# A change to a kernel

A Trainium2 kernel in raw Bass. Each change is traced through the code before it is run; then its result is given, and at the end why.

## The inputs

From the reference program:

~~~python
kernel_name = 'mk_seq_preln_d1_jaxref_r8_4fbdae'
_drawn_inputs = setup_inputs
def setup_inputs(seed: int=0):
    np.random.seed(seed)
    _w = jnp.asarray
    def _L0_attn_setup():
        import jax, jax.numpy as jnp
        import numpy as np
        DIM = 128
        NHEAD = 16
        HEAD_DIM = DIM // NHEAD
        def _rotate_half(t):
            h = t.shape[-1] // 2
            return jnp.concatenate([-t[..., h:], t[..., :h]], axis=-1)
        key = jax.random.key(seed)
        ks = jax.random.split(key, 5)
        B, N = (4, 256)
        return {'x': jax.random.normal(ks[0], (B, N, DIM), dtype=jnp.float32), 'qkv_w': jax.random.normal(ks[1], (3 * DIM, DIM), dtype=jnp.float32) * 0.02, 'qkv_b': jax.random.normal(ks[2], (3 * DIM,), dtype=jnp.float32) * 0.02, 'proj_w': jax.random.normal(ks[3], (DIM, DIM), dtype=jnp.float32) * 0.02, 'proj_b': jax.random.normal(ks[4], (DIM,), dtype=jnp.float32) * 0.02}
    _L0_attn_in = _L0_attn_setup()
    def _L0_ffn_setup():
        import jax, jax.numpy as jnp
        import numpy as np
        B, S, H, E = (2, 1024, 128, 8)
        SCALE = 0.5
        key = jax.random.key(seed)
        k1, k2 = jax.random.split(key)
        x = jax.random.normal(k1, (B, S, H), dtype=jnp.float32)
        gate_w = jax.random.normal(k2, (E, H), dtype=jnp.float32) * 0.02
        coeff = SCALE * (1.0 + 0.05 * jnp.arange(E, dtype=jnp.float32))
        expert_w = coeff[:, None, None] * jnp.eye(H, dtype=jnp.float32)
        return {'x': x, 'gate_w': gate_w, 'expert_w': expert_w}
    _L0_ffn_in = _L0_ffn_setup()
    _d = {'L0_attn_x': _L0_attn_in['x'], 'L0_attn_qkv_w': _L0_attn_in['qkv_w'], 'L0_attn_qkv_b': _L0_attn_in['qkv_b'], 'L0_attn_proj_w': _L0_attn_in['proj_w'], 'L0_attn_proj_b': _L0_attn_in['proj_b'], 'L0_ffn_gate_w': _L0_ffn_in['gate_w'], 'L0_ffn_expert_w': _L0_ffn_in['expert_w']}
    _x0 = _d['L0_attn_x']
    _d['L0_attn_x'] = jax.random.normal(jax.random.fold_in(jax.random.key(seed), 1), (4, 1024, 128), dtype=_x0.dtype)
    del _x0
    return _d
def setup_inputs(seed=0):
    import zlib
    import numpy as np
    out = dict(_drawn_inputs(seed))
    spreads = {}
    factors = {'L0_attn_qkv_w': 8.0, 'L0_attn_qkv_b': 8.0, 'L0_attn_proj_w': 8.0, 'L0_attn_proj_b': 2.721}
    for name, (base, spread) in spreads.items():
        noise = np.random.default_rng([zlib.crc32(name.encode()), seed]).standard_normal(out[name].shape)
        drawn = base * np.exp(spread * noise) if base else spread * noise
        out[name] = jnp.asarray(drawn.astype(out[name].dtype))
    for name, factor in factors.items():
        out[name] = (out[name] * factor).astype(out[name].dtype)
    return out
~~~

## The kernel

This version passes the check below. Parts that the changes do not touch are left out, as marked.

~~~python
import concourse.bass as bass
from concourse import mybir
from contextlib import ExitStack
P = 128
B, N, D = 4, 1024, 128
H, HD = 16, 8
E = 8
TILES = B * N // P
TPB = N // P
HALF = 512
UT = HALF // P
HEADS = B * H
SCALE = float(HD) ** -0.5
EPS = 1e-5
OR = HD + 1
CG = 32
Q_PARTS = [0, 1, 2, 0, 1, 0]
K_PARTS = [0, 0, 0, 1, 1, 2]
SPLITS = 3
SROWS = len(Q_PARTS) * HD
CROWS = SROWS + SPLITS
GROUPS_C = P // HD
HALF_R = HALF // GROUPS_C
BLOCK = N // GROUPS_C
QH = 4
QUADS = HEADS // QH
STEPS = 32
LAG_S = 8
LUMP = 4
S_OFF = STEPS + LAG_S
V_OFF = S_OFF + LUMP
T_DEN = V_OFF + STEPS + 3
T_MAX = STEPS + 1
SLOTS = 16
EV = E // 2
def layer_kernel(nc, x, qkv_w, qkv_b, proj_w, proj_b, gate_w, expert_w, ident_rot_c, cos_c, sin_c, rank_c, out, parts, heads_t, rden_t):
    f32, bf16 = mybir.dt.float32, mybir.dt.bfloat16
    ALU, ACT, AX = mybir.AluOpType, mybir.ActivationFunctionType, mybir.AxisListType
    ctx = ExitStack()
    with ctx:
        def sb(name, shape, dt=f32):
            return ctx.enter_context(nc.sbuf_tensor(name, shape, dt))
        def pb(name, shape, dt=f32):
            return ctx.enter_context(nc.psum_tensor(name, shape, dt))
        def sem(name):
            return ctx.enter_context(nc.semaphore(name))
        x_sb = sb("x_sb", [P, TILES, D])
        v_all = sb("v_all", [P, TILES, D])
        ident_rot = sb("ident_rot", [P, 2, P])
        ident = ident_rot[:, 0, :]
        ident_bf = sb("ident_bf", [P, P], bf16)
        cos_t = sb("cos_t", [P, N])
        sin_t = sb("sin_t", [P, N])
        w_nat = sb("w_nat", [P, 3, D])
        w_t = sb("w_t", [P, 5, P])
        b_cols = sb("b_cols", [P, 2])
# ... lines 57 to 71 left out
        rstd = sb("rstd", [P, TILES])
        xn = sb("xn", [P, 2, UT, D])
        xn_t = sb("xn_t", [P, 2, HALF])
        rc = sb("rc", [P, 2, 2, HALF])
        rope = sb("rope", [P, 2, HALF])
        res1 = sb("res1", [P, 2, HALF])
        split_sb = sb("split_sb", [P, 2, SPLITS, HALF], bf16)
        q_mx = sb("q_mx", [P, 4, N], bf16)
        k_mx = sb("k_mx", [P, 4, N], bf16)
        q_sc = sb("q_sc", [P, 4, N], bf16)
        k_sc = sb("k_sc", [P, 4, N], bf16)
        prob = sb("prob", [P, SLOTS, 2, HALF])
        v_ring = sb("v_ring", [P, 2, TPB, QH, CG])
        mx = sb("mx", [P, 2, QH, TPB, 2])
        mneg = sb("mneg", [P, 2, QH, TPB])
        mres = sb("mres", [P, 2, QH, TPB])
        zeros = sb("zeros", [P, QH, TPB])
        msp = sb("msp", [P, 2, QH, SPLITS, TPB], bf16)
        ms_t = sb("ms_t", [QH * SPLITS * TPB, 2, P], bf16)
        o_sb = sb("o_sb", [P, 2, HALF])
        den = sb("den", [QH * GROUPS_C, 2, BLOCK])
        rden = sb("rden", [QH * GROUPS_C, 2, BLOCK])
        a_raw, a_rden = rc[:, 0, :, :], rc[:, 1, :, :]
        a_t = rope
        x1 = res1[:, :, :].rearrange("p g (t d) -> p g t d", d=D)
        z = xn
# ... lines 98 to 112 left out
        ps_s = [pb(f"ps_s{i}", [P, 2 * HALF]) for i in range(2)]
        ps_o = pb("ps_o", [P, HALF])
# ... lines 115 to 127 left out
        s_nat, s_mx, s_neg, s_mh, s_mr, s_mm, s_msp = sem("max_scores_in_psum"), sem("max_taken"), sem("max_negated"), sem("max_high"), sem("max_residue"), sem("max_middle"), sem("max_split")
        s_mt_ps, s_mt_sb = sem("max_rows_in_psum"), sem("max_rows_in_sbuf")
        s_mrow = [sem("max_rows_placed_even"), sem("max_rows_placed_odd")]
        s_sc, s_exp, s_pv, s_vr, s_o = sem("scores_in_psum"), sem("exp_done"), sem("lump_done"), sem("v_ring_filled"), sem("half_in_sbuf")
        s_den, s_rd, s_rdst = sem("den_loaded"), sem("den_inverted"), sem("rden_stored")
        s_xb, s_den_last, s_rdst_last = sem("x_biased"), sem("last_den_loaded"), sem("last_rden_stored")
        t_at = [sem("attn_staged_even"), sem("attn_staged_odd")]
        t_an, t_y_ps = sem("attn_normalised"), sem("proj_in_psum")
        t_x1, t_bn, t_mv, t_std, t_rstd, t_z = sem("x1_made"), sem("t_bn_stats"), sem("t_mean_var"), sem("t_std"), sem("t_rstd"), sem("z_made")
        t_zt_ps, t_zt_sb, t_g_ps = sem("z_t_in_psum"), sem("z_t_in_sbuf"), sem("gate_in_psum")
        t_hit, t_best, t_rnk, t_brnk, t_oh = sem("best_hit"), sem("best_score"), sem("ranked"), sem("best_rank"), sem("onehot_made")
        t_x1z, t_e_ps, t_selV, t_selA = sem("x1_plus_z"), sem("experts_in_psum"), sem("selected_by_vector"), sem("selected_by_scalar")
        t_s4, t_s2, t_s1, t_out = sem("summed_to_4"), sem("summed_to_2"), sem("summed_to_1"), sem("out_made")
        s_ost = [sem("first_half_stored"), sem("second_half_stored")]
        s_out = sem("out_stored")
        out_t = out.rearrange("b (t p) d -> p (b t) d", p=P)
        block = ctx.enter_context(nc.Block())
        def at(t, off, base, it):
            q, u = divmod(t - off, STEPS)
            if isinstance(base, int) and not 0 <= base + q < QUADS:
                return None, 0, 0, 0
            return base + q, q % 2, it + q // 2, u
        def turns(eng, turn, peel=1):
            turn(0, 0, 2 * peel * STEPS)
            with eng.Fori(peel, QUADS // 2) as it:
                turn(it * 2, it, 2 * STEPS)
            turn(QUADS, QUADS // 2, T_DEN + 1)
        def sums_at(rows, g):
            return rows.rearrange("c (j n) -> c j n", j=H)[:, bass.ds((g % (H // QH)) * QH, QH), bass.ds((g // (H // QH)) * BLOCK, BLOCK)]
        def need(eng, semaphore, count):
            if not isinstance(count, int) or count > 0:
                eng.wait_ge(semaphore, count)
        UNITS = TILES // UT
        STATS = [(0, TPB), (TPB, TILES)]
        def units(eng, unit, peel=0):
            for n in range(2 * peel):
                unit(n, n % 2, 2)
            with eng.Fori(peel, UNITS // 2 - 1) as it:
                for g in range(2):
                    unit(it * 2 + g, g, 2)
            unit(UNITS - 2, 0, 1)
            unit(UNITS - 1, 1, 0)
        @block.sync
        def _(sp):
# ... lines 172 to 184 left out
            def park(f):
                for s in range(SPLITS):
                    for qk in range(2):
                        if s == 0:
                            sp.wait_ge(s_hi, f * 2 + qk + 1)
                        elif s == 1:
                            sp.wait_ge(s_mid, f * 2 + qk + 1)
                        else:
                            sp.wait_ge(s_lo, f * 2 + qk + 1)
                        sp.dma_start(parts[qk, :, s, :, bass.ds(f * HALF, HALF)], split_sb[:, qk, s, :]).then_inc(s_parts[qk], 16)
            def parked(units_done):
                for qk in range(2):
                    sp.wait_ge(s_parts[qk], 16 * SPLITS * (units_done + 1))
            def load_stacks(g, par, q_to, k_to, signal):
                for j in range(QH):
                    h = (g % (H // QH)) * QH + j
                    row, pair = 64 * (j % 2), par * 2 + j // 2
                    for s in range(SPLITS):
                        k = SPLITS - s
                        rows = slice(row + K_PARTS.index(s) * HD, row + (K_PARTS.index(s) + k) * HD)
                        col = bass.ds((g // (H // QH)) * N, N)
                        sp.dma_start(q_to[rows, pair, :], parts[0, bass.ds(h, 1), 0:k, :, col].rearrange("a s d n -> (a s d) n")).then_inc(signal, 16)
                        sp.dma_start(k_to[rows, pair, :], parts[1, bass.ds(h, 1), s, :, col].broadcast_to((k, HD, N))).then_inc(signal, 16)
            def store_half(g, half, k):
                sp.wait_ge(s_o, g * 2 + half + 1)
                for j in range(QH):
                    tok = ((g % (H // QH)) * QH + j) * (N // QH) + (g // (H // QH)) * BLOCK
                    sp.dma_start(heads_t[half * 8:(half + 1) * 8, :, bass.ds(tok, BLOCK)].rearrange("c o r -> o c r"),
                                 o_sb[j * CG:j * CG + OR, half, :].rearrange("o (c r) -> o c r", r=BLOCK)).then_inc(s_ost[half], 16)
            def feed(g, par, k, last=False):
                if not last:
                    need(sp, s_nat, g * STEPS * 2)
                    load_stacks(g + 1, 1 - par, q_mx, k_mx, s_mstack[1 - par])
                need(sp, s_sc, (g - 1) * STEPS)
                load_stacks(g, par, q_sc, k_sc, s_sstack[par])
                if not isinstance(g, int) or g > 0:
                    store_half(g - 1, 0, k)
                sp.wait_ge(s_mt_sb, g + 1)
                for j in range(QH):
                    row = 64 * (j % 2) + SROWS
                    for s in range(SPLITS):
                        src = (j * SPLITS + s) * TPB
                        sp.dma_start(q_sc[row + s:row + s + 1, par * 2 + j // 2, :].rearrange("a (t q) -> a t q", q=P),
                                     ms_t[src:src + TPB, par, :]).then_inc(s_mrow[par], 16)
                if not isinstance(g, int) or g > 0:
                    store_half(g - 1, 1, k)
            for f in range(2):
                park(f)
            parked(2)
# ... lines 234 to 242 left out
                    feed(it * 2 + g, g, it)
            for g in range(QUADS - 2, QUADS):
                feed(g, g % 2, 0, g == QUADS - 1)
            for half in range(2):
                store_half(QUADS - 1, half, 0)
            def stage(n, g):
                tok = bass.ds(n * HALF, HALF)
                sp.dma_start(a_raw[:, g, :], heads_t[:, 0:HD, tok]).then_inc(t_at[g], 16)
                sp.dma_start(a_rden[:, g, :], rden_t[:, tok].rearrange("c (a n) -> c a n", a=1).broadcast_to((GROUPS_C, HD, HALF))).then_inc(t_at[g], 16)
            sp.wait_ge(s_rdst, 16 * (QUADS - 1))
            for n in range(2):
                stage(n, n)
            for half in range(2):
                sp.wait_ge(s_ost[half], 16 * QH * QUADS)
            sp.dma_start(den[:, 1, :], sums_at(heads_t[:, HD, :], QUADS - 1)).then_inc(s_den_last, 16)
            sp.wait_ge(s_rd, QUADS)
            sp.dma_start(sums_at(rden_t, QUADS - 1), rden[:, 1, :]).then_inc(s_rdst_last, 16)
            sp.wait_ge(s_rdst_last, 16)
            def store(n, g, ahead):
                if ahead == 2:
                    sp.wait_ge(t_an, n + 1)
                    stage(n + 2, g)
                sp.wait_ge(t_out, n + 1)
                sp.dma_start(out_t[:, bass.ds(n * UT, UT), :], y_all[:, bass.ds(n * UT, UT), :]).then_inc(s_out, 16)
            units(sp, store)
            sp.wait_ge(s_out, 16 * UNITS)
        @block.gpsimd
        def _(pool):
            nc.gpsimd.memset(eps_c[:, :], EPS).then_inc(s_eps, 1)
            for qk in range(2):
                nc.gpsimd.memset(credit[:, qk:qk + 1], 0.0).then_inc(s_parts[qk], 16 * SPLITS)
            nc.gpsimd.memset(credit[:, 4:5], 0.0).then_inc(s_rope, 2)
            nc.gpsimd.memset(zeros[:, :, :], 0.0)
            nc.gpsimd.memset(v_ring[:, :, :, :, :], 1.0)
            nc.gpsimd.memset(k_sc[:, :, :], 1.0).then_inc(s_ones, 1)
            pool.wait_ge(s_wqkv, 48)
            nc.gpsimd.tensor_copy(ident_bf[:, :], ident).then_inc(s_idbf, 1)
            def residues(f, g, ahead):
                for qk in range(2):
                    pool.wait_ge(s_rc, f * 2 + qk + 1 + 2)
                    nc.gpsimd.tensor_tensor(rope[:, qk, :], rc[:, qk, 0, :], rc[:, qk, 1, :], ALU.add).then_inc(s_rope, 1)
                for qk in range(2):
                    pool.wait_ge(s_hi, f * 2 + qk + 1)
                    nc.gpsimd.tensor_tensor(res1[:, qk, :], rope[:, qk, :], split_sb[:, qk, 0, :], ALU.subtract).then_inc(s_res, 1)
                for qk in range(2):
                    pool.wait_ge(s_mid, f * 2 + qk + 1)
                    nc.gpsimd.tensor_tensor(split_sb[:, qk, 2, :], res1[:, qk, :], split_sb[:, qk, 1, :], ALU.subtract).then_inc(s_lo, 1)
            units(pool, residues)
            pool.wait_ge(s_v_sb, UNITS + 1)
            def values(g, p):
                need(pool, s_pv, (g - 1) * (STEPS // LUMP))
                nc.gpsimd.tensor_copy(v_ring[:, p, :, :, 0:HD], v_all[:, bass.ds((g // (H // QH)) * TPB, TPB), bass.ds((g % (H // QH)) * QH * HD, QH * HD)]
                                      .rearrange("p t (j d) -> p t j d", d=HD)).then_inc(s_vr, 1)
            def split_max(g, p):
                pool.wait_ge(s_neg, g + 1)
                need(pool, s_mt_ps, g - 1)
                nc.gpsimd.tensor_tensor(msp[:, p, :, 0, :], mneg[:, p, :, :], zeros[:, :, :], ALU.subtract).then_inc(s_mh, 1)
                pool.wait_ge(s_mh, g + 1)
                nc.gpsimd.tensor_tensor(mres[:, p, :, :], mneg[:, p, :, :], msp[:, p, :, 0, :], ALU.subtract).then_inc(s_mr, 1)
                pool.wait_ge(s_mr, g + 1)
                nc.gpsimd.tensor_tensor(msp[:, p, :, 1, :], mres[:, p, :, :], zeros[:, :, :], ALU.subtract).then_inc(s_mm, 1)
                pool.wait_ge(s_mm, g + 1)
                nc.gpsimd.tensor_tensor(msp[:, p, :, 2, :], mres[:, p, :, :], msp[:, p, :, 1, :], ALU.subtract).then_inc(s_msp, 1)
            def sums(g, p):
                for half in range(2):
                    pool.wait_ge(s_ost[half], 16 * QH * (g + 1))
                pool.dma_start(den[:, p, :], sums_at(heads_t[:, HD, :], g)).then_inc(s_den, 16)
                pool.wait_ge(s_rd, g + 1)
                pool.dma_start(sums_at(rden_t, g), rden[:, p, :]).then_inc(s_rdst, 16)
            def quad(g, p):
                values(g, p)
                split_max(g, p)
                if not isinstance(g, int) or g > 0:
                    sums(g - 1, 1 - p)
            quad(0, 0)
            pool.wait_ge(s_rows, 32)
            pool.wait_ge(s_xn, UNITS)
            nc.gpsimd.tensor_tensor(x_sb[:, :, :], x_sb[:, :, :], pb_row[:, :].rearrange("p (a d) -> p a d", a=1).broadcast_to((P, TILES, D)), ALU.add).then_inc(s_xb, 1)
            quad(1, 1)
            with pool.Fori(1, QUADS // 2) as it:
                for p in range(2):
                    quad(it * 2 + p, p)
            def normalise(n, g):
                pool.wait_ge(t_at[g], 32 * ((n - g) // 2 + 1))
                nc.gpsimd.tensor_tensor(a_t[:, g, :], a_raw[:, g, :], a_rden[:, g, :], ALU.mult).then_inc(t_an, 1)
            def combine(n, g, ahead):
                pool.wait_ge(t_z, n + 1)
                need(pool, t_out, n - 1)
                nc.gpsimd.tensor_tensor(x1z[:, g, :, :], x1[:, g, :, :], z[:, g, :, :], ALU.add).then_inc(t_x1z, 1)
                for t in range(UT):
                    c = n * UT + t + 1
                    pool.wait_ge(t_selV, c)
                    pool.wait_ge(t_selA, c)
                    nc.gpsimd.tensor_tensor(sel[:, t % 2, 0:4, :], sel[:, t % 2, 0:4, :], sel[:, t % 2, 4:8, :], ALU.add).then_inc(t_s4, 1)
                    pool.wait_ge(t_s4, c)
                    nc.gpsimd.tensor_tensor(sel2[:, g, t, :, :], sel[:, t % 2, 0:2, :], sel[:, t % 2, 2:4, :], ALU.add).then_inc(t_s2, 1)
                    if t == 0 and ahead == 2:
                        normalise(n + 2, g)
# ... lines 341 to 344 left out
        def _(act):
# ... lines 346 to 351 left out
            def xt_copy(f, g):
                act.wait_ge(s_xt_ps, f + 1)
                nc.scalar.activation(xn_t[:, g, :], ps_m[:, :], ACT.Copy).then_inc(s_xt_sb, 1)
            def high_middle(f, g, ahead):
                for qk in range(2):
                    act.wait_ge(s_rope, f * 2 + qk + 1 + 2)
                    act.wait_ge(s_parts[qk], 16 * SPLITS * (f + 1))
                    nc.scalar.activation(split_sb[:, qk, 0, :], rope[:, qk, :], ACT.Copy).then_inc(s_hi, 1)
                if ahead:
                    xt_copy(f + 1, 1 - g)
                for qk in range(2):
                    act.wait_ge(s_res, f * 2 + qk + 1)
                    nc.scalar.activation(split_sb[:, qk, 1, :], res1[:, qk, :], ACT.Copy).then_inc(s_mid, 1)
            xt_copy(0, 0)
            units(act, high_middle)
            def turn(base, it, steps):
                for t in range(steps):
                    g, par, k, u = at(t, S_OFF, base, it)
                    if g is not None:
                        if u % LUMP == 0:
                            need(act, s_pv, g * (STEPS // LUMP) + u // LUMP - SLOTS // LUMP + 1)
                        act.wait_ge(s_sc, g * STEPS + u + 1)
                        nc.scalar.activation(prob[:, u % SLOTS, :, :].rearrange("p a q -> p (a q)"), ps_s[u % 2][:, :], ACT.Exp, scale=SCALE).then_inc(s_exp, 1)
                    g, par, k, u = at(t, T_MAX, base, it)
                    if g is not None and u == 0:
                        act.wait_ge(s_mt_ps, g + 1)
                        need(act, s_mrow[par], 16 * SPLITS * QH * k)
                        nc.scalar.activation(ms_t[:, par, :], ps_mt, ACT.Copy).then_inc(s_mt_sb, 1)
                    g, par, k, u = at(t, V_OFF + 1, base, it)
                    if g is not None and u % (STEPS // 2) == STEPS // 2 - LUMP:
                        half = u // (STEPS // 2)
                        act.wait_ge(s_pv, (g * 2 + half + 1) * (STEPS // 2 // LUMP))
                        need(act, s_ost[half], 16 * QH * g)
                        nc.scalar.activation(o_sb[:, half, :], ps_o[:, :], ACT.Copy).then_inc(s_o, 1)
            turns(act, turn)
            def root(n, g):
                act.wait_ge(t_mv, n * UT + UT)
                nc.scalar.activation(stdt[:, g, :], mvt[:, g, :, 1], ACT.Sqrt, bias=eps_c[:, :]).then_inc(t_std, 1)
            def z_copy(n, g):
                act.wait_ge(t_zt_ps, n + 1)
                nc.scalar.activation(z_t[:, g, :], ps_m[:, :], ACT.Copy).then_inc(t_zt_sb, 1)
            def select(n, g, t):
                act.wait_ge(t_e_ps, n * UT + t + 1)
                act.wait_ge(t_oh, n + 1)
                need(act, t_s2, n * UT + t - 1)
                for e in range(EV, E):
                    ins = nc.scalar.activation(sel[:, t % 2, e, :], ps_s[t % 2][:, e * D:(e + 1) * D], ACT.Copy, scale=onehot[:, g, t, e:e + 1])
                ins.then_inc(t_selA, 1)
            def tail_unit(n, g, ahead):
                select(n, g, 0)
                select(n, g, 1)
                if ahead:
                    root(n + 1, 1 - g)
                select(n, g, 2)
                if ahead:
                    z_copy(n + 1, 1 - g)
                select(n, g, 3)
# ... lines 409 to 412 left out
        def _(dve):
# ... lines 414 to 435 left out
            def normalise(f, g):
                for t in range(UT):
                    c = f * UT + t
                    ins = nc.vector.tensor_scalar(xn[:, g, t, :], x_sb[:, bass.ds(c, 1), :].rearrange("p a d -> p (a d)"),
                                                  mv[:, bass.ds(c, 1), 0:1].rearrange("p a s -> p (a s)"), rstd[:, bass.ds(c, 1)], ALU.subtract, ALU.mult)
                ins.then_inc(s_xn, 1)
            def rotate(f, g, ahead):
                if ahead:
                    normalise(f + 1, 1 - g)
                for qk in range(2):
# ... lines 446 to 448 left out
                    for a, table in ((0, cos_t), (1, sin_t)):
# ... lines 450 to 453 left out
                        ins = nc.vector.scalar_tensor_tensor(to, src, b_qk[:, a, qk:qk + 1], tab, ALU.add, ALU.mult)
                    ins.then_inc(s_rc, 1)
                dve.wait_ge(s_v_ps, f + 1)
                nc.vector.tensor_tensor(v_all[:, bass.ds(f * UT, UT), :], ps_o[:, :].rearrange("p (t d) -> p t d", t=UT),
                                        vb_row[:, :].rearrange("p (a d) -> p a d", a=1).broadcast_to((P, UT, D)), ALU.add).then_inc(s_v_sb, 1)
            normalise(0, 0)
            units(dve, rotate)
            def invert(g, par):
                if isinstance(g, int) and g == QUADS - 1:
                    dve.wait_ge(s_den_last, 16)
                else:
                    dve.wait_ge(s_den, 16 * (g + 1))
                need(dve, s_rdst, 16 * (g - 1))
                nc.vector.reciprocal(rden[:, par, :], den[:, par, :]).then_inc(s_rd, 1)
            def turn(base, it, steps):
                for t in range(steps):
                    g, par, k, u = at(t, 0, base, it)
                    if g is not None:
                        if u == 0:
                            need(dve, s_neg, g - 1)
                        pair, half, tile = u % 2, u // 2 % 2, u // 4
                        for j in range(2):
                            dve.wait_ge(s_nat, (g * STEPS + u) * 2 + j + 1)
                            nc.vector.tensor_reduce(mx[:, par, pair * 2 + j, tile, half:half + 1], ps_nat[j][:, :], AX.X, ALU.max).then_inc(s_mx, 1)
                        if u == STEPS - 1:
                            dve.wait_ge(s_mx, (g + 1) * STEPS * 2)
                            need(dve, s_msp, g - 1)
                            nc.vector.tensor_reduce(mneg[:, par, :, :], mx[:, par, :, :, :], AX.X, ALU.max, negate=True).then_inc(s_neg, 1)
                    g, par, k, u = at(t, T_DEN, base, it)
                    if g is not None and u == 0 and not (isinstance(g, int) and g == QUADS - 1):
                        invert(g, par)
            turns(dve, turn, 2)
            def residual(n, g):
                dve.wait_ge(t_y_ps, n + 1)
                nc.vector.tensor_tensor(x1[:, g, :, :], ps_o[:, :].rearrange("p (t d) -> p t d", t=UT), x_sb[:, bass.ds(n * UT, UT), :], ALU.add).then_inc(t_x1, 1)
                dve.wait_ge(t_x1, n + 1)
                for t in range(UT):
                    nc.vector.bn_stats(bn6t[:, g, t, :], x1[:, g, t, :]).then_inc(t_bn, 1)
                dve.wait_ge(t_bn, n * UT + UT)
                nc.vector.memset(credit[:, 5:6], 0.0)
                for t in range(UT):
                    nc.vector.bn_aggr(mvt[:, g, t, :], bn6t[:, g, t, :]).then_inc(t_mv, 1)
            def second_norm(n, g):
                dve.wait_ge(t_std, n + 1)
                nc.vector.reciprocal(rstdt[:, g, :], stdt[:, g, :]).then_inc(t_rstd, 1)
                dve.wait_ge(t_rstd, n + 1)
                for t in range(UT):
                    ins = nc.vector.tensor_scalar(z[:, g, t, :], x1[:, g, t, :], mvt[:, g, t, 0:1], rstdt[:, g, t:t + 1], ALU.subtract, ALU.mult)
                ins.then_inc(t_z, 1)
# ... lines 503 to 515 left out
            def select(n, g, t):
                dve.wait_ge(t_e_ps, n * UT + t + 1)
                dve.wait_ge(t_oh, n + 1)
                need(dve, t_s2, n * UT + t - 1)
                nc.vector.tensor_tensor(sel[:, t % 2, 0:EV, :], ps_s[t % 2][:, 0:EV * D].rearrange("p (e d) -> p e d", d=D),
                                        onehot[:, g, t, 0:EV].rearrange("p (e a) -> p e a", a=1).broadcast_to((P, EV, D)), ALU.mult).then_inc(t_selV, 1)
            def finish(n, g):
                dve.wait_ge(t_s2, n * UT + UT)
                nc.vector.tensor_tensor(sel2[:, g, :, 0, :], sel2[:, g, :, 0, :], sel2[:, g, :, 1, :], ALU.add).then_inc(t_s1, 1)
                dve.wait_ge(t_s1, n + 1)
                dve.wait_ge(t_x1z, n + 1)
                nc.vector.tensor_tensor(y_all[:, bass.ds(n * UT, UT), :], sel2[:, g, :, 0, :], x1z[:, g, :, :], ALU.add).then_inc(t_out, 1)
# ... lines 528 to 549 left out
        def _(pe):
# ... lines 551 to 566 left out
            def tokens_t(f, g):
                pe.wait_ge(s_xn, f + 1)
                for t in range(UT):
                    ins = nc.tensor.transpose(ps_m[:, t * P:(t + 1) * P], xn[:, g, t, :], ident)
                ins.then_inc(s_xt_ps, 1)
# ... lines 572 to 592 left out
            def turn(base, it, steps):
                for t in range(steps):
                    g, par, k, u = at(t, 0, base, it)
                    if g is not None:
                        pair, half, tile = u % 2, u // 2 % 2, u // 4
                        if u == 0:
                            pe.wait_ge(s_mstack[par], 16 * 2 * SPLITS * QH * (k + 1))
                        for j in range(2):
                            need(pe, s_mx, (g * STEPS + u) * 2 + j - 1)
                            rows = slice(64 * j, 64 * j + SROWS)
                            mm(ps_nat[j][:, :], q_mx[rows, par * 2 + pair, tile * P:(tile + 1) * P], k_mx[rows, par * 2 + pair, half * HALF:(half + 1) * HALF],
                               start=True, stop=True).then_inc(s_nat, 1)
                    g, par, k, u = at(t, S_OFF, base, it)
                    if g is not None:
                        pair, tile, half = u % 2, u // 2 % TPB, u // (2 * TPB)
                        if u == 0:
                            pe.wait_ge(s_sstack[par], 16 * 2 * SPLITS * QH * (k + 1))
                            pe.wait_ge(s_mrow[par], 16 * SPLITS * QH * (k + 1))
                        need(pe, s_exp, g * STEPS + u - 1)
                        for j in range(2):
                            rows = slice(64 * j, 64 * j + CROWS)
                            ins = mm(ps_s[u % 2][:, j * HALF:(j + 1) * HALF], k_sc[rows, par * 2 + pair, tile * P:(tile + 1) * P],
                                     q_by_c[rows, par * 2 + pair, half * 8:(half + 1) * 8, :, :], start=True, stop=True)
                        ins.then_inc(s_sc, 1)
                    g, par, k, u = at(t, V_OFF, base, it)
                    if g is not None and u % LUMP == 0:
                        half = u // (STEPS // 2)
                        if u == 0:
                            pe.wait_ge(s_vr, g + 1)
                        if u % (STEPS // 2) == 0:
                            need(pe, s_o, g * 2 + half)
                        pe.wait_ge(s_exp, g * STEPS + u + LUMP)
                        for tile in (u // 2 % TPB, u // 2 % TPB + 1):
                            for j in range(QH):
                                ins = mm(ps_o[j * CG:(j + 1) * CG, :], v_ring[:, par, tile, j, :], prob[:, tile * 2 + j // 2, j % 2, :],
                                         start=tile == 0, stop=tile == TPB - 1)
                        ins.then_inc(s_pv, 1)
                    g, par, k, u = at(t, T_MAX, base, it)
                    if g is not None and u == 0:
                        pe.wait_ge(s_msp, g + 1)
                        need(pe, s_mt_sb, g)
                        nc.tensor.transpose(ps_mt, msp[:, par, :, :, :].rearrange("p j s t -> p (j s t)"), ident_bf[:, :]).then_inc(s_mt_ps, 1)
            turns(pe, turn)
            def attn_proj(n, g):
                pe.wait_ge(t_an, n + 1)
                for t in range(UT):
                    ins = mm(ps_o[:, t * P:(t + 1) * P], a_t[:, g, t * P:(t + 1) * P], pw_t[:, :], start=True, stop=True)
                ins.then_inc(t_y_ps, 1)
            def gates(n, g):
                pe.wait_ge(t_z, n + 1)
                for t in range(UT):
                    ins = nc.tensor.transpose(ps_m[:, t * P:(t + 1) * P], z[:, g, t, :], ident)
                ins.then_inc(t_zt_ps, 1)
                pe.wait_ge(t_zt_sb, n + 1)
                for t in range(UT):
                    ins = mm(ps_m[:, t * E:(t + 1) * E], z_t[:, g, t * P:(t + 1) * P], gw_t[:, :], start=True, stop=True)
                ins.then_inc(t_g_ps, 1)
            def experts(n, g, t):
                need(pe, t_selV, n * UT + t - 1)
                need(pe, t_selA, n * UT + t - 1)
                for half in range(2):
                    ins = mm(ps_s[t % 2][:, half * HALF:(half + 1) * HALF], z_t[:, g, t * P:(t + 1) * P],
                             ew_t[:, half * 4:(half + 1) * 4, :].rearrange("p e d -> p (e d)"), start=True, stop=True)
                ins.then_inc(t_e_ps, 1)
            def tail_unit(n, g, ahead):
                experts(n, g, 0)
                if ahead:
                    attn_proj(n + 1, 1 - g)
                experts(n, g, 1)
                experts(n, g, 2)
                if ahead:
                    gates(n + 1, 1 - g)
                experts(n, g, 3)
            attn_proj(0, 0)
            gates(0, 0)
            units(pe, tail_unit, 1)
_INS = ["L0_attn_x", "L0_attn_qkv_w", "L0_attn_qkv_b", "L0_attn_proj_w", "L0_attn_proj_b", "L0_ffn_gate_w", "L0_ffn_expert_w"]
def _constants():
# ... lines 671 to 678 left out
    rank = np.tile(np.arange(E, 0, -1, dtype=np.float32), (P, UT, 1))
    return {"ident_rot": id_rot, "cos": np.cos(angle, dtype=np.float32), "sin": np.sin(angle, dtype=np.float32), "rank": rank}
def kernel(**inputs):
# ... lines 682 to 691 left out
    for name, a in arrays.items():
        args.append(nc.dram_tensor(name, a.shape, _mybir.dt.float32, kind="ExternalInput").ap())
    out = nc.dram_tensor("out_0", (B, N, D), _mybir.dt.float32, kind="ExternalOutput").ap()
    parts = nc.dram_tensor("parts", (2, H, SPLITS, HD, B * N), _mybir.dt.bfloat16).ap()
    heads_t = nc.dram_tensor("heads_t", (GROUPS_C, OR, B * N), _mybir.dt.float32).ap()
    rden_t = nc.dram_tensor("rden_t", (GROUPS_C, B * N), _mybir.dt.float32).ap()
# ... lines 698 to 701 left out
~~~

## The check

Each version is built for the chip and then run in the instruction-level simulator with its race detector on. The run must end, and the outputs must be finite and agree with the reference within bounds. A version can fail by a data race, a semaphore race, a deadlock, NaN or inf, wrong values, a read of memory that it has not written, or a refusal by the build. The simulator fills memory that was never written with NaN and refuses most reads of bytes that still belong to an earlier tile.

## Change 1, to the kernel above

~~~diff
--- before.py
+++ after.py
@@ -12,11 +12,11 @@
 HEADS = B * H
 SCALE = float(HD) ** -0.5
 EPS = 1e-5
-OR = HD + 1
+SPLITS = 3
+OR = SPLITS * HD + 1
 CG = 32
 Q_PARTS = [0, 1, 2, 0, 1, 0]
 K_PARTS = [0, 0, 0, 1, 1, 2]
-SPLITS = 3
 SROWS = len(Q_PARTS) * HD
 CROWS = SROWS + SPLITS
 GROUPS_C = P // HD
@@ -25,16 +25,21 @@
 QH = 4
 QUADS = HEADS // QH
 STEPS = 32
-LAG_S = 8
+LAG_S = 12
 LUMP = 4
 S_OFF = STEPS + LAG_S
-V_OFF = S_OFF + LUMP
-T_DEN = V_OFF + STEPS + 3
+V_OFF = S_OFF + 8
+T_HI = 3
+T_LOW = 5
+T_DEN = V_OFF + STEPS + 8
 T_MAX = STEPS + 1
-SLOTS = 16
+T_VAL = STEPS // 2
+SLOTS = 8
+SHARE = 4
+SHIFT = 7.5
 EV = E // 2
 def layer_kernel(nc, x, qkv_w, qkv_b, proj_w, proj_b, gate_w, expert_w, ident_rot_c, cos_c, sin_c, rank_c, out, parts, heads_t, rden_t):
-    f32, bf16 = mybir.dt.float32, mybir.dt.bfloat16
+    f32, bf16, f16 = mybir.dt.float32, mybir.dt.bfloat16, mybir.dt.float16
     ALU, ACT, AX = mybir.AluOpType, mybir.ActivationFunctionType, mybir.AxisListType
     ctx = ExitStack()
     with ctx:
@@ -49,8 +54,9 @@
         ident_rot = sb("ident_rot", [P, 2, P])
         ident = ident_rot[:, 0, :]
         ident_bf = sb("ident_bf", [P, P], bf16)
-        cos_t = sb("cos_t", [P, N])
-        sin_t = sb("sin_t", [P, N])
+        scratch = sb("scratch", [P, 8, HALF])
+        cos_t = scratch[:, 0:2, :].rearrange("p a n -> p (a n)")
+        sin_t = scratch[:, 2:4, :].rearrange("p a n -> p (a n)")
         w_nat = sb("w_nat", [P, 3, D])
         w_t = sb("w_t", [P, 5, P])
         b_cols = sb("b_cols", [P, 2])
@@ -72,7 +78,7 @@
         rstd = sb("rstd", [P, TILES])
         xn = sb("xn", [P, 2, UT, D])
         xn_t = sb("xn_t", [P, 2, HALF])
-        rc = sb("rc", [P, 2, 2, HALF])
+        rc = scratch[:, 4:8, :].rearrange("p (k a) n -> p k a n", k=2)
         rope = sb("rope", [P, 2, HALF])
         res1 = sb("res1", [P, 2, HALF])
         split_sb = sb("split_sb", [P, 2, SPLITS, HALF], bf16)
@@ -81,17 +87,23 @@
         q_sc = sb("q_sc", [P, 4, N], bf16)
         k_sc = sb("k_sc", [P, 4, N], bf16)
         prob = sb("prob", [P, SLOTS, 2, HALF])
-        v_ring = sb("v_ring", [P, 2, TPB, QH, CG])
+        p_hi = sb("p_hi", [P, SLOTS, 2, HALF], f16)
+        p_lo = sb("p_lo", [P, SLOTS, 2, HALF], f16)
+        v_ring = sb("v_ring", [P, 2, TPB, QH, CG], bf16)
+        v_quad = sb("v_quad", [P, TPB, QH, HD])
+        v_res = sb("v_res", [P, TPB, QH, HD])
         mx = sb("mx", [P, 2, QH, TPB, 2])
         mneg = sb("mneg", [P, 2, QH, TPB])
         mres = sb("mres", [P, 2, QH, TPB])
-        zeros = sb("zeros", [P, QH, TPB])
+        zeros = sb("zeros", [P, TPB, QH, HD])
+        shift = sb("shift", [P, 1])
         msp = sb("msp", [P, 2, QH, SPLITS, TPB], bf16)
         ms_t = sb("ms_t", [QH * SPLITS * TPB, 2, P], bf16)
         o_sb = sb("o_sb", [P, 2, HALF])
         den = sb("den", [QH * GROUPS_C, 2, BLOCK])
         rden = sb("rden", [QH * GROUPS_C, 2, BLOCK])
-        a_raw, a_rden = rc[:, 0, :, :], rc[:, 1, :, :]
+        a_raw = scratch[:, 0:6, :].rearrange("p (g s) n -> p g s n", g=2)
+        a_rden = scratch[:, 6:8, :]
         a_t = rope
         x1 = res1[:, :, :].rearrange("p g (t d) -> p g t d", d=D)
         z = xn
@@ -128,11 +140,13 @@
         s_nat, s_mx, s_neg, s_mh, s_mr, s_mm, s_msp = sem("max_scores_in_psum"), sem("max_taken"), sem("max_negated"), sem("max_high"), sem("max_residue"), sem("max_middle"), sem("max_split")
         s_mt_ps, s_mt_sb = sem("max_rows_in_psum"), sem("max_rows_in_sbuf")
         s_mrow = [sem("max_rows_placed_even"), sem("max_rows_placed_odd")]
-        s_sc, s_exp, s_pv, s_vr, s_o = sem("scores_in_psum"), sem("exp_done"), sem("lump_done"), sem("v_ring_filled"), sem("half_in_sbuf")
+        s_sc, s_exp, s_pv, s_o = sem("scores_in_psum"), sem("exp_done"), sem("lump_done"), sem("half_in_sbuf")
+        s_ph, s_plP, s_plV = sem("high_parts_of_p"), sem("low_parts_by_gpsimd"), sem("low_parts_by_vector")
+        s_vq, s_vh, s_vres, s_vm, s_vr = sem("v_of_quad"), sem("high_v"), sem("v_residue"), sem("middle_v"), sem("v_ring_filled")
         s_den, s_rd, s_rdst = sem("den_loaded"), sem("den_inverted"), sem("rden_stored")
-        s_xb, s_den_last, s_rdst_last = sem("x_biased"), sem("last_den_loaded"), sem("last_rden_stored")
+        s_xb = sem("x_biased")
         t_at = [sem("attn_staged_even"), sem("attn_staged_odd")]
-        t_an, t_y_ps = sem("attn_normalised"), sem("proj_in_psum")
+        t_as, t_au, t_an, t_y_ps = sem("attn_low_middle"), sem("attn_summed"), sem("attn_normalised"), sem("proj_in_psum")
         t_x1, t_bn, t_mv, t_std, t_rstd, t_z = sem("x1_made"), sem("t_bn_stats"), sem("t_mean_var"), sem("t_std"), sem("t_rstd"), sem("z_made")
         t_zt_ps, t_zt_sb, t_g_ps = sem("z_t_in_psum"), sem("z_t_in_sbuf"), sem("gate_in_psum")
         t_hit, t_best, t_rnk, t_brnk, t_oh = sem("best_hit"), sem("best_score"), sem("ranked"), sem("best_rank"), sem("onehot_made")
@@ -205,20 +219,29 @@
                         col = bass.ds((g // (H // QH)) * N, N)
                         sp.dma_start(q_to[rows, pair, :], parts[0, bass.ds(h, 1), 0:k, :, col].rearrange("a s d n -> (a s d) n")).then_inc(signal, 16)
                         sp.dma_start(k_to[rows, pair, :], parts[1, bass.ds(h, 1), s, :, col].broadcast_to((k, HD, N))).then_inc(signal, 16)
-            def store_half(g, half, k):
+            def store_half(g, half):
+                tok = [((g % (H // QH)) * QH + j) * (N // QH) + (g // (H // QH)) * BLOCK for j in range(QH)]
                 sp.wait_ge(s_o, g * 2 + half + 1)
                 for j in range(QH):
-                    tok = ((g % (H // QH)) * QH + j) * (N // QH) + (g // (H // QH)) * BLOCK
-                    sp.dma_start(heads_t[half * 8:(half + 1) * 8, :, bass.ds(tok, BLOCK)].rearrange("c o r -> o c r"),
+                    sp.dma_start(heads_t[half * 8:(half + 1) * 8, :, bass.ds(tok[j], BLOCK)].rearrange("c o r -> o c r"),
                                  o_sb[j * CG:j * CG + OR, half, :].rearrange("o (c r) -> o c r", r=BLOCK)).then_inc(s_ost[half], 16)
+            def load_sums(g, par):
+                sums = sums_at(heads_t[:, HD * SPLITS, :], g)
+                for half in range(2):
+                    sp.wait_ge(s_ost[half], 16 * QH * (g + 1))
+                sp.dma_start(den[:, par, :], sums).then_inc(s_den, 16)
+            def store_inverted(g, par):
+                sp.dma_start(sums_at(rden_t, g), rden[:, par, :]).then_inc(s_rdst, 16)
             def feed(g, par, k, last=False):
                 if not last:
                     need(sp, s_nat, g * STEPS * 2)
                     load_stacks(g + 1, 1 - par, q_mx, k_mx, s_mstack[1 - par])
                 need(sp, s_sc, (g - 1) * STEPS)
                 load_stacks(g, par, q_sc, k_sc, s_sstack[par])
-                if not isinstance(g, int) or g > 0:
-                    store_half(g - 1, 0, k)
+                if not isinstance(g, int) or g > 1:
+                    store_half(g - 2, 1)
+                    load_sums(g - 2, par)
+                    sp.wait_ge(s_rd, g - 1)
                 sp.wait_ge(s_mt_sb, g + 1)
                 for j in range(QH):
                     row = 64 * (j % 2) + SROWS
@@ -226,8 +249,10 @@
                         src = (j * SPLITS + s) * TPB
                         sp.dma_start(q_sc[row + s:row + s + 1, par * 2 + j // 2, :].rearrange("a (t q) -> a t q", q=P),
                                      ms_t[src:src + TPB, par, :]).then_inc(s_mrow[par], 16)
+                if not isinstance(g, int) or g > 1:
+                    store_inverted(g - 2, par)
                 if not isinstance(g, int) or g > 0:
-                    store_half(g - 1, 1, k)
+                    store_half(g - 1, 0)
             for f in range(2):
                 park(f)
             parked(2)
@@ -243,21 +268,24 @@
                     feed(it * 2 + g, g, it)
             for g in range(QUADS - 2, QUADS):
                 feed(g, g % 2, 0, g == QUADS - 1)
-            for half in range(2):
-                store_half(QUADS - 1, half, 0)
+            store_half(QUADS - 2, 1)
+            load_sums(QUADS - 2, 0)
+            sp.wait_ge(s_rd, QUADS - 1)
+            store_inverted(QUADS - 2, 0)
             def stage(n, g):
                 tok = bass.ds(n * HALF, HALF)
-                sp.dma_start(a_raw[:, g, :], heads_t[:, 0:HD, tok]).then_inc(t_at[g], 16)
+                for s in range(SPLITS):
+                    sp.dma_start(a_raw[:, g, s, :], heads_t[:, s * HD:(s + 1) * HD, tok]).then_inc(t_at[g], 16)
                 sp.dma_start(a_rden[:, g, :], rden_t[:, tok].rearrange("c (a n) -> c a n", a=1).broadcast_to((GROUPS_C, HD, HALF))).then_inc(t_at[g], 16)
             sp.wait_ge(s_rdst, 16 * (QUADS - 1))
             for n in range(2):
                 stage(n, n)
             for half in range(2):
-                sp.wait_ge(s_ost[half], 16 * QH * QUADS)
-            sp.dma_start(den[:, 1, :], sums_at(heads_t[:, HD, :], QUADS - 1)).then_inc(s_den_last, 16)
+                store_half(QUADS - 1, half)
+            load_sums(QUADS - 1, 1)
             sp.wait_ge(s_rd, QUADS)
-            sp.dma_start(sums_at(rden_t, QUADS - 1), rden[:, 1, :]).then_inc(s_rdst_last, 16)
-            sp.wait_ge(s_rdst_last, 16)
+            store_inverted(QUADS - 1, 1)
+            sp.wait_ge(s_rdst, 16 * QUADS)
             def store(n, g, ahead):
                 if ahead == 2:
                     sp.wait_ge(t_an, n + 1)
@@ -272,7 +300,8 @@
             for qk in range(2):
                 nc.gpsimd.memset(credit[:, qk:qk + 1], 0.0).then_inc(s_parts[qk], 16 * SPLITS)
             nc.gpsimd.memset(credit[:, 4:5], 0.0).then_inc(s_rope, 2)
-            nc.gpsimd.memset(zeros[:, :, :], 0.0)
+            nc.gpsimd.memset(zeros[:, :, :, :], 0.0)
+            nc.gpsimd.memset(shift[:, :], SHIFT)
             nc.gpsimd.memset(v_ring[:, :, :, :, :], 1.0)
             nc.gpsimd.memset(k_sc[:, :, :], 1.0).then_inc(s_ones, 1)
             pool.wait_ge(s_wqkv, 48)
@@ -289,42 +318,53 @@
                     nc.gpsimd.tensor_tensor(split_sb[:, qk, 2, :], res1[:, qk, :], split_sb[:, qk, 1, :], ALU.subtract).then_inc(s_lo, 1)
             units(pool, residues)
             pool.wait_ge(s_v_sb, UNITS + 1)
-            def values(g, p):
+            def split_values(g, p):
+                v = v_all[:, bass.ds((g // (H // QH)) * TPB, TPB), bass.ds((g % (H // QH)) * QH * HD, QH * HD)].rearrange("p t (j d) -> p t j d", d=HD)
+                hi, mid, lo = [v_ring[:, p, :, :, s * HD:(s + 1) * HD] for s in range(SPLITS)]
                 need(pool, s_pv, (g - 1) * (STEPS // LUMP))
-                nc.gpsimd.tensor_copy(v_ring[:, p, :, :, 0:HD], v_all[:, bass.ds((g // (H // QH)) * TPB, TPB), bass.ds((g % (H // QH)) * QH * HD, QH * HD)]
-                                      .rearrange("p t (j d) -> p t j d", d=HD)).then_inc(s_vr, 1)
+                nc.gpsimd.tensor_copy(v_quad[:, :, :, :], v).then_inc(s_vq, 1)
+                pool.wait_ge(s_vq, g + 1)
+                nc.gpsimd.tensor_tensor(hi, v_quad[:, :, :, :], zeros[:, :, :, :], ALU.subtract).then_inc(s_vh, 1)
+                pool.wait_ge(s_vh, g + 1)
+                nc.gpsimd.tensor_tensor(v_res[:, :, :, :], v_quad[:, :, :, :], hi, ALU.subtract).then_inc(s_vres, 1)
+                pool.wait_ge(s_vres, g + 1)
+                nc.gpsimd.tensor_tensor(mid, v_res[:, :, :, :], zeros[:, :, :, :], ALU.subtract).then_inc(s_vm, 1)
+                pool.wait_ge(s_vm, g + 1)
+                nc.gpsimd.tensor_tensor(lo, v_res[:, :, :, :], mid, ALU.subtract).then_inc(s_vr, 1)
             def split_max(g, p):
                 pool.wait_ge(s_neg, g + 1)
                 need(pool, s_mt_ps, g - 1)
-                nc.gpsimd.tensor_tensor(msp[:, p, :, 0, :], mneg[:, p, :, :], zeros[:, :, :], ALU.subtract).then_inc(s_mh, 1)
+                nc.gpsimd.tensor_tensor(msp[:, p, :, 0, :], mneg[:, p, :, :], zeros[:, 0, :, :], ALU.subtract).then_inc(s_mh, 1)
                 pool.wait_ge(s_mh, g + 1)
                 nc.gpsimd.tensor_tensor(mres[:, p, :, :], mneg[:, p, :, :], msp[:, p, :, 0, :], ALU.subtract).then_inc(s_mr, 1)
                 pool.wait_ge(s_mr, g + 1)
-                nc.gpsimd.tensor_tensor(msp[:, p, :, 1, :], mres[:, p, :, :], zeros[:, :, :], ALU.subtract).then_inc(s_mm, 1)
+                nc.gpsimd.tensor_tensor(msp[:, p, :, 1, :], mres[:, p, :, :], zeros[:, 0, :, :], ALU.subtract).then_inc(s_mm, 1)
                 pool.wait_ge(s_mm, g + 1)
                 nc.gpsimd.tensor_tensor(msp[:, p, :, 2, :], mres[:, p, :, :], msp[:, p, :, 1, :], ALU.subtract).then_inc(s_msp, 1)
-            def sums(g, p):
-                for half in range(2):
-                    pool.wait_ge(s_ost[half], 16 * QH * (g + 1))
-                pool.dma_start(den[:, p, :], sums_at(heads_t[:, HD, :], g)).then_inc(s_den, 16)
-                pool.wait_ge(s_rd, g + 1)
-                pool.dma_start(sums_at(rden_t, g), rden[:, p, :]).then_inc(s_rdst, 16)
-            def quad(g, p):
-                values(g, p)
-                split_max(g, p)
-                if not isinstance(g, int) or g > 0:
-                    sums(g - 1, 1 - p)
-            quad(0, 0)
+            def turn(base, it, steps):
+                for t in range(steps):
+                    g, par, k, u = at(t, T_VAL, base, it)
+                    if g is not None and u == 0:
+                        split_values(g, par)
+                    g, par, k, u = at(t, STEPS, base, it)
+                    if g is not None and u == 0:
+                        split_max(g, par)
+                    g, par, k, u = at(t, S_OFF + T_LOW, base, it)
+                    if g is not None and u % SHARE < SHARE - 1:
+                        pool.wait_ge(s_ph, g * (STEPS // 2) + u // 2 + 1)
+                        nc.gpsimd.tensor_tensor(p_lo[:, u % SLOTS, :, :], prob[:, u % SLOTS, :, :], p_hi[:, u % SLOTS, :, :], ALU.subtract).then_inc(s_plP, 1)
             pool.wait_ge(s_rows, 32)
             pool.wait_ge(s_xn, UNITS)
             nc.gpsimd.tensor_tensor(x_sb[:, :, :], x_sb[:, :, :], pb_row[:, :].rearrange("p (a d) -> p a d", a=1).broadcast_to((P, TILES, D)), ALU.add).then_inc(s_xb, 1)
-            quad(1, 1)
-            with pool.Fori(1, QUADS // 2) as it:
-                for p in range(2):
-                    quad(it * 2 + p, p)
+            turns(pool, turn)
             def normalise(n, g):
-                pool.wait_ge(t_at[g], 32 * ((n - g) // 2 + 1))
-                nc.gpsimd.tensor_tensor(a_t[:, g, :], a_raw[:, g, :], a_rden[:, g, :], ALU.mult).then_inc(t_an, 1)
+                a_sum = a_raw[:, g, SPLITS - 1, :]
+                pool.wait_ge(t_at[g], 16 * (SPLITS + 1) * ((n - g) // 2 + 1))
+                nc.gpsimd.tensor_tensor(a_sum, a_sum, a_raw[:, g, 1, :], ALU.add).then_inc(t_as, 1)
+                pool.wait_ge(t_as, n + 1)
+                nc.gpsimd.tensor_tensor(a_sum, a_sum, a_raw[:, g, 0, :], ALU.add).then_inc(t_au, 1)
+                pool.wait_ge(t_au, n + 1)
+                nc.gpsimd.tensor_tensor(a_t[:, g, :], a_sum, a_rden[:, g, :], ALU.mult).then_inc(t_an, 1)
             def combine(n, g, ahead):
                 pool.wait_ge(t_z, n + 1)
                 need(pool, t_out, n - 1)
@@ -368,10 +408,18 @@
                 for t in range(steps):
                     g, par, k, u = at(t, S_OFF, base, it)
                     if g is not None:
-                        if u % LUMP == 0:
-                            need(act, s_pv, g * (STEPS // LUMP) + u // LUMP - SLOTS // LUMP + 1)
+                        if u % SHARE == SHARE - 1:
+                            need(act, s_plV, g * (STEPS // SHARE) + (u - SLOTS) // SHARE + 1)
+                        else:
+                            need(act, s_plP, (g * (STEPS // SHARE) + (u - SLOTS) // SHARE) * (SHARE - 1) + u % SHARE + 1)
                         act.wait_ge(s_sc, g * STEPS + u + 1)
-                        nc.scalar.activation(prob[:, u % SLOTS, :, :].rearrange("p a q -> p (a q)"), ps_s[u % 2][:, :], ACT.Exp, scale=SCALE).then_inc(s_exp, 1)
+                        nc.scalar.activation(prob[:, u % SLOTS, :, :].rearrange("p a q -> p (a q)"), ps_s[u % 2][:, :], ACT.Exp, bias=shift[:, :], scale=SCALE).then_inc(s_exp, 1)
+                    g, par, k, u = at(t, S_OFF + T_HI, base, it)
+                    if g is not None and u % 2 == 0:
+                        act.wait_ge(s_exp, g * STEPS + u + 2)
+                        need(act, s_pv, g * (STEPS // LUMP) + (u - SLOTS) // LUMP + 1)
+                        pair = slice(u % SLOTS, u % SLOTS + 2)
+                        nc.scalar.activation(p_hi[:, pair, :, :].rearrange("p s a q -> p (s a q)"), prob[:, pair, :, :].rearrange("p s a q -> p (s a q)"), ACT.Copy).then_inc(s_ph, 1)
                     g, par, k, u = at(t, T_MAX, base, it)
                     if g is not None and u == 0:
                         act.wait_ge(s_mt_ps, g + 1)
@@ -459,10 +507,7 @@
             normalise(0, 0)
             units(dve, rotate)
             def invert(g, par):
-                if isinstance(g, int) and g == QUADS - 1:
-                    dve.wait_ge(s_den_last, 16)
-                else:
-                    dve.wait_ge(s_den, 16 * (g + 1))
+                dve.wait_ge(s_den, 16 * (g + 1))
                 need(dve, s_rdst, 16 * (g - 1))
                 nc.vector.reciprocal(rden[:, par, :], den[:, par, :]).then_inc(s_rd, 1)
             def turn(base, it, steps):
@@ -479,6 +524,10 @@
                             dve.wait_ge(s_mx, (g + 1) * STEPS * 2)
                             need(dve, s_msp, g - 1)
                             nc.vector.tensor_reduce(mneg[:, par, :, :], mx[:, par, :, :, :], AX.X, ALU.max, negate=True).then_inc(s_neg, 1)
+                    g, par, k, u = at(t, S_OFF + T_LOW, base, it)
+                    if g is not None and u % SHARE == SHARE - 1:
+                        dve.wait_ge(s_ph, g * (STEPS // 2) + u // 2 + 1)
+                        nc.vector.tensor_tensor(p_lo[:, u % SLOTS, :, :], prob[:, u % SLOTS, :, :], p_hi[:, u % SLOTS, :, :], ALU.subtract).then_inc(s_plV, 1)
                     g, par, k, u = at(t, T_DEN, base, it)
                     if g is not None and u == 0 and not (isinstance(g, int) and g == QUADS - 1):
                         invert(g, par)
@@ -621,11 +670,16 @@
                             pe.wait_ge(s_vr, g + 1)
                         if u % (STEPS // 2) == 0:
                             need(pe, s_o, g * 2 + half)
-                        pe.wait_ge(s_exp, g * STEPS + u + LUMP)
-                        for tile in (u // 2 % TPB, u // 2 % TPB + 1):
+                        last = u + LUMP - 1
+                        pe.wait_ge(s_plP, (g * (STEPS // SHARE) + last // SHARE) * (SHARE - 1) + min(last % SHARE + 1, SHARE - 1))
+                        if last % SHARE == SHARE - 1:
+                            pe.wait_ge(s_plV, g * (STEPS // SHARE) + last // SHARE + 1)
+                        for n in range(0, LUMP, 2):
+                            tile, slot = (u + n) // 2 % TPB, (u + n) % SLOTS
                             for j in range(QH):
-                                ins = mm(ps_o[j * CG:(j + 1) * CG, :], v_ring[:, par, tile, j, :], prob[:, tile * 2 + j // 2, j % 2, :],
-                                         start=tile == 0, stop=tile == TPB - 1)
+                                for part in (p_lo, p_hi):
+                                    ins = mm(ps_o[j * CG:(j + 1) * CG, :], v_ring[:, par, tile, j, :], part[:, slot + j // 2, j % 2, :],
+                                             start=tile == 0 and part is p_lo, stop=tile == TPB - 1 and part is p_hi)
                         ins.then_inc(s_pv, 1)
                     g, par, k, u = at(t, T_MAX, base, it)
                     if g is not None and u == 0:
@@ -663,6 +717,7 @@
                 if ahead:
                     gates(n + 1, 1 - g)
                 experts(n, g, 3)
+            pe.wait_ge(s_o, 2 * QUADS)
             attn_proj(0, 0)
             gates(0, 0)
             units(pe, tail_unit, 1)
~~~

### Trace

1. Diff, in order.
- Constants: `OR` 9→25, `LAG_S` 12 so `S_OFF`=44, `V_OFF`=52, `T_DEN`=92, `SLOTS`=8, with `T_HI`, `T_LOW`, `T_VAL`, `SHARE` and `SHIFT` new.
- `scratch` holds `cos_t`, `sin_t` and `rc`, later `a_raw` and `a_rden`.
- `p_hi` and `p_lo` are f16; `v_ring` is bf16; `v_quad`, `v_res` and `shift` are new; `zeros` is larger.
- Semaphores: `s_ph`, `s_plP`, `s_plV`, `s_vq`..`s_vm`, `t_as` and `t_au` are added; `s_den_last` and `s_rdst_last` go.
- SP: `feed` stores `g-2` half 1 and `g-1` half 0, and loads and stores the sums. `stage` makes four DMAs and runs before the last stores.
- GpSimd: `split_values`, a `turn` schedule, and `normalise` with two adds.
- ACT: new waits before Exp, a bias, and the `p_hi` copy. DVE: every fourth `p_lo`, and `invert` with one semaphore. PE: two passes per product, and a wait on `s_o`.

2. Space per partition. `prob` drops from 65536 to 32768 bytes, and `p_hi` and `p_lo` add 16384 each, net 0. `v_ring` drops from 8192 to 4096; `v_quad` and `v_res` add 2048; `zeros` adds 896. `scratch` is 16384, equal to the old 4096+4096+8192. The sum shrinks.

3. Does the `scratch` sharing collide? `rc` takes rows 4:8, `cos_t` 0:2, `sin_t` 2:4, all disjoint. `a_raw` and `a_rden` are written only by `stage`, behind `sp.wait_ge(s_rdst, 16 * (QUADS - 1))`, long after rotation: `turns` on GpSimd and DVE follow `units`, and `s_rd` derives from them.

4. Row layout. `v_ring` columns 0:24 are hi, mid and lo; 24:32 keep the memset 1.0. Output row 24 is the denominator, and `heads_t[:, HD * SPLITS, :]` reads row 24. `heads_t` has `OR`=25 rows, and 25 ≤ `CG`=32. The attention rows s*8..s*8+8 are loaded one part at a time. Consistent.

5. Values. Exp peaks near e^7.5 ≈ 1808, under the f16 limit. hi plus lo keep about 22 bits, and small terms lose at most about 2^-25 against a sum of at least 1808. The factor e^7.5 cancels, since the denominator uses the same parts. Is bf16 weights against f16 moving data legal? Both are 2-byte; the Trainium skill does not say that they must match. This stays a small build risk.

6. PSUM groups. `start=tile == 0 and part is p_lo`: the first product for each j starts, and p_hi then adds. The four j outputs sit at partitions 0, 32, 64 and 96, and the PSUM page makes zero regions bank × quadrant, so each j clears only its own.

7. Slot indices. A score at u has pair u%2 and tile u//2%8. PV at u, n takes `slot=(u+n)%8`, tile `(u+n)//2%8` and `part[:, slot + j//2, j%2]`. For u=4, n=2, j=3: tile 3, slot 7, which was written by u=7, pair 1. Right.

8. Reuse of `prob`. g=1, u=0 needs `s_plP` ≥ (8-2)*3+0+1 = 19. The previous holder is g=0, u=24: six groups of three, plus one, is 19. u=3 needs `s_plV` ≥ 8-2+1 = 7, and holder u=27 is the seventh. The first trip gives counts ≤ 0 and skips. The p_hi reader of `prob` precedes through `s_ph`.

9. Reuse of `p_hi`/`p_lo`. At g=1, u=2 ACT needs `s_pv` ≥ 8+(-6)//4+1 = 7, and lump seven holds u=24..27, the old pair 26,27. Writers of p_lo wait on `s_ph`, so the same release covers them. Old p_hi reads by GpSimd and DVE finish before the lump, through `s_plP` and `s_plV`. PE waits for `last=3`: 3 and 1 at the first lump, all four slots.

10. Could the pipeline lock? PE lump u0 is at step 52+u0. It needs `s_ph` of pair u0+2, issued by ACT at 49+u0 after exp u0+5, whose scores PE issued at 49+u0. That `s_ph` needs lump u0-8, already issued. Exp u0+5 needs low part u0-3, from an earlier pair. Nothing points forward.

11. SP against the rest, middle quad g. `feed(g)` waits for `s_o` of g-2 half 1 (ACT step 32g+17), `s_rd` g-1 (DVE step 32(g-2)+92 = 32g+28), `s_mt_sb` (32g+33), then `s_o` of g-1 half 0 (32g+33, after T_MAX in the same ACT step). The rows it places are needed by PE at 32g+44. ACT's copy of g-1 half 0 needs `s_ost[0]` for g-2, stored in `feed(g-1)`. No cycle. The call sites of feeds 0 and 1 are partly left out.

12. The ends. GpSimd and ACT peel 64 steps; in the loop at base 2 the smallest q for offsets 47, 49 and 53 is -2, so g ≥ 0. DVE's T_DEN gives q=-3 at t=0, but u≠0 there; t=28 gives q=-2. The last turn has 93 steps: t=28 inverts 14. SP then stores 14 half 1, loads, waits for 15 and stores. The call to `invert` for 15 is left out; its count 256 matches sixteen loads.

13. Early `stage`. Units 0 and 1 read tokens 0..1023, heads 0..3, so quads 0, 4, 8 and 12. Their halves and inverses are done by `s_rdst` ≥ 240, and quad 15 writes other tokens. Units 6 and 7 follow the wait for 256. `t_at` gets 64 per stage, and `normalise` waits for 64 times the turn.

14. Is `s_rdst` ambiguous? `invert(g)` waits for 16*(g-1), and store g-1 raises the same semaphore as g-2. The DMA page warns that two DMAs on one semaphore can fill each other's count. The rule and count are the base's; the change moves these DMAs from the GpSimd queue to SP's. A whole feed separates the two issues, and SP waits on `s_rd`, behind the load of the sums between them, before the later one. This is a possible fault, and the move does not add another increment.

15. `s_den`: SP waits on `s_rd` before the next load, so its counts are unambiguous. `s_ost[half]` likewise: the next store of that half needs `s_o`, gated by `s_ost`.

16. `split_values`. `v_quad` is rewritten after its readers were waited on through `s_vh` and `s_vres`. `v_res` is read last by `lo`; `split_max(g)` lies between (steps 32g+16, 32g+32, 32g+48), and its waits on later GpSimd completions on the same partitions cover that. `v_ring[p]` is behind `s_pv` (g-1)*8, so g-2 is done. PE waits on `s_vr`.

17. `shift` is memset before `s_ones` and before `residues` on GpSimd; ACT waits on `s_rope` from GpSimd in `high_middle`. Written before Exp.

18. Tail. `pe.wait_ge(s_o, 2 * QUADS)` keeps `attn_proj` off `ps_o` until the last ACT copy, which is needed because `t_an` no longer implies it. It also covers `ps_s`, since the last lump follows all exps.

19. Weighing. No certain fault was found. The riskiest new access is the rewriting of `p_hi` and `p_lo` in eight slots, closed by `need(act, s_pv, g * (STEPS // LUMP) + (u - SLOTS) // LUMP + 1)`. Remaining doubts are the shared `s_rdst` and the mixed bf16/f16 product. The forecast is a pass.

Verdict before the run: it passes the check (chance of passing: 77 in 100).

### Result

The version passed the check.

## Why change 1 passed

A near version failed with a data race:

~~~text
PsumBankConflict: PSUM bank conflict (core 0): PE WRITE(ps_o) and the earlier Activation READ(ps_o) both use PSUM bank 6, partitions 0-31, and nothing orders them: the earlier instruction is Activation instruction #859 and engine PE is only synchronized with Activation instructions through #858.
Prior Instruction I-2889 : ACT Activation wait:S[second_half_stored]>=960 out=[dt.float32@o_sb_set+512:[[1024, 128], [1, 512]]] in=[dt.float32@ps_o_set:[[512, 128], [1, 512]], 0, 1, 0] func=ActivationFunctionType.Copy  update:S[half_in_sbuf]++1
[cut]
~~~

From that version to this one:

~~~diff
--- before.py
+++ after.py
@@ -718,4 +718,5 @@
                     gates(n + 1, 1 - g)
                 experts(n, g, 3)
+            pe.wait_ge(s_o, 2 * QUADS)
             attn_proj(0, 0)
             gates(0, 0)
~~~

The easiest break is `ps_o` where the attention phase meets the tail. ACT copies the last half of quad 15 out of it with `nc.scalar.activation(o_sb[:, half, :], ps_o[:, :], ACT.Copy)`, and PE then reuses the bank in `attn_proj(0, 0)`.

In the base kernel SP ran `store_half(QUADS - 1, half, 0)` for both halves before `stage`. That function waits on `s_o`, so `t_at`, then `t_an`, implied that ACT's last copy was over. The change stages units 0 and 1 before those stores, because they need only quads 0, 4, 8 and 12. `t_an` ≥ 1 therefore no longer covers quad 15.

The near version differs only by lacking `pe.wait_ge(s_o, 2 * QUADS)`. Its message names ACT's read with `second_half_stored>=960`, and 16·4·15 = 960 is quad 15, half 1. It says that PE is synchronized only through ACT instruction #858, one before that read. The PE write is likely the first product of `attn_proj(0, 0)`; the message does not print it. The added wait asks for 32, the increment carried by that very copy.

The deciding rule is the message's: accesses by two engines to one PSUM bank and partitions need an order. The Trainium skill's PSUM page says the same, per bank and quadrant.

The trace in hindsight. The forecast was right. Step 18 decided it: it names the added wait and that `t_an` stopped being enough, though step 19 ranked the `p_hi`/`p_lo` slots as riskier.

Step 3 is false in "`a_raw` and `a_rden` are written only by `stage`": `normalise` on GpSimd also writes `a_raw[:, g, SPLITS - 1, :]` through `a_sum`, after its `t_at` wait.

Step 14 is false in "the move does not add another increment": quad 15's store used `s_rdst_last` and now raises `s_rdst`, making 16 increments by 16 instead of 15, and the last wait 256.

The pass settles for the checker the bf16 with f16 product and the shared `s_rdst`; the passing version still has both, and for the chip they stay open. Steps 11 and 12 touched left-out call sites.

To carry over. When loads for the next phase are moved ahead of the last stores, list what the old order implied for other engines: here the PE's reuse of `ps_o` needed its own wait on ACT's last copy.
